# A change to a kernel

A Trainium2 kernel in raw Bass. Each change is traced through the code before it is run; then its result is given, and at the end why.

## The inputs

The reference program's inputs, by name, type and shape:

~~~text
L0_attn_x: float32 [4, 512, 256]
L0_attn_wq: float32 [2048, 256]
L0_attn_wk: float32 [512, 256]
L0_attn_wv: float32 [512, 256]
L0_attn_wo: float32 [256, 2048]
L0_attn_key_weights: float32 [16]
L0_ffn_router_w: float32 [256, 8]
L0_ffn_router_b: float32 [8]
L0_ffn_expert_w: float32 [8, 256, 256]
L0_ffn_expert_b: float32 [8, 256]
L0_ffn_proj_w: float32 [256, 256]
L0_ffn_proj_b: float32 [256]
L0_ffn_norm_w: float32 [256]
~~~

## The kernel

This version passes the check below. Parts that the changes do not touch are left out, as marked.

~~~python
from contextlib import ExitStack
import numpy as np
import concourse.bass as bass
from concourse import mybir
F32 = mybir.dt.float32
F32R = mybir.dt.float32r
U32 = mybir.dt.uint32
ALU = mybir.AluOpType
ACT = mybir.ActivationFunctionType
P = 128
D = 256
C = D // P
BATCH, SEQ = 4, 512
# ... lines 14 to 16 left out
HEADS, KV, HD = 16, 4, 128
G = HEADS // KV
NR = G + 1
# ... lines 20 to 22 left out
QKV = (G + 2) * HD
GW = C * QKV + G * D
COLS = C * E + C * D + E * C
ROWS = 2 * D + 2 * E + HEADS
BIG = 1e30
ROPE_BASE = 10000.0
def step_buffers(ga, gb, gc):
    half = C * (QKV - 2 * HD)
    wb = [gb[:, n * half:(n + 1) * half].rearrange("p (c n) -> p c n", c=C) for n in range(2)]
# ... lines 32 to 34 left out
def ffn_phase(nc, tag, d, shared, step_sems, passed, first, split, out):
    x, ident, z, zh, zl, e_raw, wa_hi, wa_lo, cosT, sinT, ga, gb, gc, vT = shared
    raw_done, vt_done, wb_in, swap_in = step_sems
    with ExitStack() as ctx:
# ... lines 39 to 44 left out
        e_hi, e_lo = sb("e_hi", [P, E, C * D], F32R), sb("e_lo", [P, E, C * D], F32R)
        cols = sb("cols", [P, COLS])
        r_raw = cols[:, 0:C * E].rearrange("p (c e) -> p c e", c=C)
        p_raw = cols[:, C * E:C * E + C * D].rearrange("p (c d) -> p c d", c=C)
        e_bias = cols[:, C * E + C * D:COLS]
        p_hi, p_lo = sb("p_hi", [P, C, D], F32R), sb("p_lo", [P, C, D], F32R)
        r_hl = sb("r_hl", [P, C, P], F32R)
        r_h0 = sb("r_h0", [P, C, P], F32R)
        rows = sb("rows", [P, ROWS])
        p_bias, n_w, r_bias = rows[:, 0:D], rows[:, D:2 * D], rows[:, 2 * D:2 * D + E]
        iota, kw = rows[:, 2 * D + E:2 * D + 2 * E], rows[:, 2 * D + 2 * E:ROWS]
# ... lines 56 to 58 left out
        zres = sb("zres", [P, 2 * BT, D])
# ... lines 60 to 74 left out
        y, sq = sb("y", [P, BT, D]), sb("sq", [P, BT, D])
# ... lines 76 to 79 left out
        if first:
            a_raw, a_hi, a_lo = ga, gb, gc
            wb, raw, swap = step_buffers(ga, gb, gc)
# ... lines 83 to 103 left out
        RING = len(ex_ps)
# ... lines 105 to 111 left out
        LAST = BATCH - 1
        J0 = 0 if first else 1
        def block_of(j):
            return j - BATCH if isinstance(j, int) and j >= BATCH else j
        block = ctx.enter_context(nc.Block())
        @block.sync
        def _(sp):
# ... lines 119 to 135 left out
            for e in range(E):
                if first:
                    sp.dma_start(e_raw[:, e, :], d["expert_w"][e]).then_inc(e_in[e], 16)
                if e == 1:
                    sp.dma_start(rows[:], d["rows"].partition_broadcast(P)).then_inc(rows_in, 16)
# ... lines 141 to 174 left out
        def _(pool):
# ... lines 176 to 183 left out
            def residual(j):
                if first or not (isinstance(j, int) and j == 0):
                    pool.wait_ge(z_done, BT * (j - J0) + BT)
                pool.tensor_tensor(zres[:, bass.ds((j % 2) * BT, BT), :], z[:],
                                   p_bias.unsqueeze(1).to_broadcast([P, BT, D]), ALU.add).then_inc(zres_done, 1)
            def scale_queries(i):
                pool.wait_ge(consts, 2)
                pool.wait_ge(a_in, 16 * i + 16)
                for c in range(C):
                    q = a_raw[:, c * QKV + HD:c * QKV + QKV - HD].rearrange("p (h d) -> p h d", h=G)
                    pool.tensor_tensor(q, q, kw[:, bass.ds(i * G, G)].unsqueeze(2).to_broadcast([P, G, HD]),
# ... lines 195 to 198 left out
            def add_rows(i):
                pool.wait_ge(xn_done, BT * i + BT)
                xb = x[:, bass.ds(i * BT, BT), :]
                pool.tensor_tensor(xb, xb, y[:], ALU.add).then_inc(x_done, 1)
            def body(i, prev, more):
# ... lines 204 to 209 left out
                for j, e in enumerate(SUMS if more else SUMS[:2]):
                    for f in range(C):
# ... lines 212 to 218 left out
                        pool.tensor_tensor(acc[:, f, :], acc[:, f, :], u_ring[n % 4][:], ALU.add).then_inc(acc_done, 1)
# ... lines 220 to 223 left out
                if not more:
                    for f in range(C):
                        e3, e4 = (u_ring[(C * e + f) % 4] for e in (3, 4))
                        pool.wait_ge(mult_done, MULT0 + C * E * i + C * 4 + f + 1)
                        pool.tensor_tensor(e4[:], e4[:], e3[:], ALU.add).then_inc(acc_done, 1)
                    for f in range(C):
# ... lines 230 to 232 left out
                        pool.tensor_tensor(e4[:], e4[:], last5[:, f, :], ALU.add).then_inc(acc_done, 1)
# ... lines 234 to 248 left out
        def _(dve):
            dve.sem_inc(mult_done, MULT0)
            def norm_stats(j):
                b, k = block_of(j), (j - J0) * BT
                if isinstance(j, int) and j >= BATCH:
# ... lines 254 to 260 left out
                dve.tensor_scalar(ve[:], mv[:, :, 1], LN_EPS, None, ALU.add).then_inc(ln_var, 1)
            def norm_rows(j):
                b = block_of(j)
                dve.wait_ge(rstd_done, j - J0 + 1)
                if isinstance(j, int) and j > BATCH:
                    dve.wait_ge(tz_done, C * j)
                elif not isinstance(j, int) or j > 0:
                    dve.wait_ge(zres_done, j)
                for t in range(BT):
                    dve.tensor_scalar(z[:, t, :], x[:, bass.ds(b * BT + t, 1), :], mv[:, t, 0:1], rs[:, t:t + 1],
                                      ALU.subtract, ALU.mult).then_inc(z_done, 1)
            def z_rest(j):
                for c in range(C):
                    dve.wait_ge(zhi_done, C * (j - J0) + c + 1)
                    to = bass.ds(block_of(j) * SEQ, SEQ)
                    dve.tensor_tensor(zl[:, c, to], t_ps[c][:], zh[:, c, to].bitcast(F32), ALU.subtract).then_inc(zlo_done, 1)
            def gating(j):
# ... lines 278 to 280 left out
                dve.tensor_tensor(l0[:], lp[:, :, E:2 * E], r_bias.unsqueeze(1).to_broadcast([P, BT, E]),
                                  ALU.add).then_inc(gate, 1)
                dve.wait_ge(gate, g + 1)
                dve.tensor_tensor(lg[:], lp[:, :, 0:E], l0[:], ALU.add).then_inc(gate, 1)
# ... lines 285 to 288 left out
                dve.tensor_tensor(gap[:].unsqueeze(2), top[:, :, 0:1], top[:, :, 1:2], ALU.subtract).then_inc(gap_done, 1)
# ... lines 290 to 298 left out
                dve.tensor_scalar(w0[:], th[:], 0.5, 0.5, ALU.mult, ALU.add).then_inc(gate, 1)
                dve.tensor_scalar(w1[:], th[:], -0.5, 0.5, ALU.mult, ALU.add).then_inc(gate, 1)
# ... lines 301 to 304 left out
                dve.tensor_tensor(full[:], oh0[:], oh1[:], ALU.add).then_inc(gate, 1)
# ... lines 306 to 309 left out
                dve.tensor_tensor(fw[:, :, E:2 * E], full[:], full_hi[:].bitcast(F32), ALU.subtract).then_inc(fw_done, 1)
            def expert_rest(e):
                dve.wait_ge(e_hi_done, e + 1)
                dve.tensor_tensor(e_lo[:, e, :], e_raw[:, e, :], e_hi[:, e, :].bitcast(F32), ALU.subtract).then_inc(e_lo_done, 1)
            def sum_rest(i):
                for f in range(C):
                    dve.wait_ge(chi_done, C * i + f + 1)
                    dve.tensor_tensor(cl[:, f, :], acc[:, f, :], ch[:, f, :].bitcast(F32), ALU.subtract).then_inc(clo_done, 1)
            def add_sixth(f):
                e6, e7 = s_ring[(C * 6 + f) % 4], s_ring[(C * 7 + f) % 4]
                dve.wait_ge(mult_done, MULT0 + C * E * LAST + C * 7 + f + 1)
                dve.tensor_tensor(e7[:], e7[:], e6[:], ALU.add).then_inc(pair_done, 1)
            def add_middle(f):
# ... lines 323 to 325 left out
                dve.tensor_tensor(e7[:], e7[:], u_ring[(C * 4 + f) % 4][:], ALU.add).then_inc(pair_done, 1)
            def last_rest():
                for f in range(C):
                    dve.wait_ge(chi_done, C * BATCH + f + 1)
                    dve.tensor_tensor(cl_last[:, f, :], s_ring[(C * 7 + f) % 4][:], ch_last[:, f, :].bitcast(F32),
                                      ALU.subtract).then_inc(clo_done, 1)
            def add_last_residual(t):
# ... lines 333 to 336 left out
                dve.tensor_tensor(y[:, t, :], ex_ps[t][:, 0:D], zres[:, (LAST % 2) * BT + t, :], ALU.add).then_inc(yadd_done, 1)
            def add_residual(i, u):
# ... lines 339 to 342 left out
                dve.tensor_tensor(y[:, 2 * u:2 * u + 2, :], w_ps[u][:].rearrange("p (t d) -> p t d", t=2),
                                  zres[:, bass.ds((i % 2) * BT + 2 * u, 2), :], ALU.add).then_inc(yadd_done, 1)
            def mean_square(i):
                dve.wait_ge(sq_done, BT * i + BT)
                dve.tensor_scalar(ms[:], ss[:], 1.0 / D, RMS_EPS, ALU.mult, ALU.add).then_inc(rms, 1)
# ... lines 348 to 352 left out
            def group_rest(i, half):
                part = slice(half * GW // 2, (half + 1) * GW // 2)
                dve.wait_ge(a_hi_done, 2 * i + half + 1)
                dve.tensor_tensor(a_lo[:, part], a_raw[:, part], a_hi[:, part].bitcast(F32), ALU.subtract).then_inc(a_lo_done, 1)
            def body(i, prev, more):
# ... lines 358 to 371 left out
                for e in range(E):
# ... lines 373 to 393 left out
                    if e == 0 and not prev:
# ... lines 395 to 397 left out
                        dve.tensor_tensor(p_lo[:], p_raw, p_hi[:].bitcast(F32), ALU.subtract).then_inc(p_split, 1)
# ... lines 399 to 404 left out
                    if more and e in (5, 7):
                        dve.wait_ge(mult_done, MULT0 + C * E * i + C * e + C)
                        for f in range(C):
                            even, odd = u_ring[(C * (e - 1) + f) % 4], u_ring[(C * e + f) % 4]
                            dve.tensor_tensor(odd[:], odd[:], even[:], ALU.add).then_inc(pair_done, 1)
# ... lines 410 to 426 left out
            dve.tensor_tensor(r_hl[:, :, E:2 * E], r_raw, r_hl[:, :, 0:E].bitcast(F32), ALU.subtract).then_inc(r_split, 1)
# ... lines 428 to 455 left out
            for u in range(2):
                half = slice(2 * u, 2 * u + 2)
                dve.wait_ge(sq_done, BT * LAST + 2 * u + 2)
                dve.tensor_scalar(ms[:, half], ss[:, half], 1.0 / D, RMS_EPS, ALU.mult, ALU.add).then_inc(rms, 1)
            if first:
                z_rest(BATCH + 1)
            for u in range(2):
# ... lines 463 to 467 left out
                xb = x[:, LAST * BT + 2 * u:LAST * BT + 2 * u + 2, :]
                dve.tensor_tensor(xb, xb, y[:, 2 * u:2 * u + 2, :], ALU.add).then_inc(x_done, 1)
        @block.scalar
        def _(act):
            act.sem_inc(silu_done, SILU0)
            def z_lead(j):
                for c in range(C):
                    act.wait_ge(tz_done, C * (j - J0) + c + 1)
                    act.activation(zh[:, c, bass.ds(block_of(j) * SEQ, SEQ)], t_ps[c][:], ACT.Copy).then_inc(zhi_done, 1)
            def logits_out(j):
                act.wait_ge(rout_done, j + 1)
                act.activation(rT[:], t_ps[0][0:2 * E, :], ACT.Copy).then_inc(rT_done, 1)
# ... lines 480 to 482 left out
            def weights_out(j):
                act.wait_ge(tw_done, j + 1)
                act.activation(wT[:], t_ps[0][0:2 * E, :], ACT.Copy).then_inc(wT_done, 1)
            def expert_lead(e):
                if first:
                    act.wait_ge(e_in[e], 16)
                act.activation(e_hi[:, e, :], e_raw[:, e, :], ACT.Copy).then_inc(e_hi_done, 1)
# ... lines 490 to 496 left out
            def sum_lead(i):
                for f in range(C):
                    act.wait_ge(acc_done, ACC * i + (C if isinstance(i, int) and i == LAST else ACC - C) + f + 1)
                    act.activation(ch[:, f, :], acc[:, f, :], ACT.Copy).then_inc(chi_done, 1)
            def last_lead():
                for f in range(C):
                    act.wait_ge(pair_done, PAIRS * LAST + 2 * f + 2)
                    act.activation(ch_last[:, f, :], s_ring[(C * 7 + f) % 4][:], ACT.Copy).then_inc(chi_done, 1)
            def squares(i):
                for t in range(BT):
                    act.wait_ge(yadd_done, 2 * i + (t if isinstance(i, int) and i == LAST else t // 2) + 1)
                    act.activation(sq[:, t, :], y[:, t, :], ACT.Square, accum_out=ss[:, t:t + 1]).then_inc(sq_done, 1)
            def group_lead(i, half):
                if half == 0:
                    act.wait_ge(a_scaled, C * i + C)
                    if not (isinstance(i, int) and i == 0):
                        act.wait_ge(a_out, 32 * i)
                part = slice(half * GW // 2, (half + 1) * GW // 2)
                act.activation(a_hi[:, part], a_raw[:, part], ACT.Copy).then_inc(a_hi_done, 1)
            def step_out(k):
                act.wait_ge(ex_done, C * E * BATCH + k + 1)
                if k < NR:
                    if k == 0:
                        act.wait_ge(a_lo_done, C * KV)
                    act.activation(raw[k], step_ps[k][:], ACT.Copy).then_inc(raw_done, 1)
                else:
                    act.activation(vT[:], step_ps[k][:], ACT.Copy).then_inc(vt_done, 1)
            def body(i, prev, more):
# ... lines 525 to 536 left out
                else:
# ... lines 538 to 544 left out
                    act.activation(p_hi[:], p_raw, ACT.Copy).then_inc(e_hi_done, 1)
# ... lines 546 to 579 left out
        def _(pe):
            def transpose_z(j):
                pe.wait_ge(z_done, BT * (j - J0) + BT)
                if isinstance(j, int) and j > BATCH:
# ... lines 584 to 588 left out
            def router(j):
                if first or not (isinstance(j, int) and j == 0):
# ... lines 591 to 606 left out
            def expert(i, e, chunks=range(C)):
                if isinstance(i, int) and i == 0:
                    pe.wait_ge(e_lo_done, e + 1)
                for f in chunks:
                    n = C * e + f
                    pe.wait_ge(silu_done, C * E * i + n + 1)
                    bank = ex_ps[n % RING][:]
                    b = bass.ds(i * SEQ, SEQ)
                    for c in range(C):
                        w = slice(c * D + f * P, c * D + (f + 1) * P)
                        pe.matmul(bank, e_hi[:, e, w], zh[:, c, b], start=(c == 0), stop=False)
                        pe.matmul(bank, e_hi[:, e, w], zl[:, c, b], start=False, stop=False)
                        r = pe.matmul(bank, e_lo[:, e, w], zh[:, c, b], start=False, stop=(c == C - 1))
# ... lines 620 to 628 left out
            def project(i):
                pe.wait_ge(clo_done, C * i + C)
                for u in range(2):
                    for t in range(2):
                        tok = slice((2 * u + t) * P, (2 * u + t + 1) * P)
                        o = w_ps[u][:, t * D:(t + 1) * D]
                        for f in range(C):
                            pe.matmul(o, ch[:, f, tok], p_hi[:, f, :], start=(f == 0), stop=False)
                            pe.matmul(o, ch[:, f, tok], p_lo[:, f, :], start=False, stop=False)
                            r = pe.matmul(o, cl[:, f, tok], p_hi[:, f, :], start=False, stop=(f == C - 1))
                    r.then_inc(y_done, 1)
            def project_first():
                pe.wait_ge(clo_done, C * LAST + C)
                for t in range(BT):
                    pe.wait_ge(silu_done, C * E * BATCH + t + 1)
                    tok, o = slice(t * P, (t + 1) * P), ex_ps[t][:, 0:D]
                    for f in range(C):
                        pe.matmul(o, ch[:, f, tok], p_hi[:, f, :], start=(f == 0), stop=False)
                        pe.matmul(o, ch[:, f, tok], p_lo[:, f, :], start=False, stop=False)
                        pe.matmul(o, cl[:, f, tok], p_hi[:, f, :], start=False, stop=False)
            def project_rest():
                for f in range(C):
                    pe.wait_ge(clo_done, C * BATCH + f + 1)
                    for t in range(BT):
                        tok, o = slice(t * P, (t + 1) * P), ex_ps[t][:, 0:D]
                        pe.matmul(o, ch_last[:, f, tok], p_hi[:, f, :], start=False, stop=False)
                        pe.matmul(o, ch_last[:, f, tok], p_lo[:, f, :], start=False, stop=False)
                        r = pe.matmul(o, cl_last[:, f, tok], p_hi[:, f, :], start=False, stop=(f == C - 1))
                        if f == C - 1:
                            r.then_inc(y_done, 1)
            def step_project(k):
# ... lines 660 to 663 left out
                (hi, lo), w = ((wa_hi, wa_lo), k) if k < 2 else (wb, k - 2)
                w = slice(w * HD, (w + 1) * HD)
                for c in range(C):
                    pe.matmul(step_ps[k][:], hi[:, c, w], zh[:, c, 0:SEQ], start=(c == 0), stop=False)
                    pe.matmul(step_ps[k][:], hi[:, c, w], zl[:, c, 0:SEQ], start=False, stop=False)
                    r = pe.matmul(step_ps[k][:], lo[:, c, w], zh[:, c, 0:SEQ], start=False, stop=(c == C - 1))
# ... lines 670 to 732 left out
def attention_phase(nc, d, shared, step_sems, passed, split):
    x, ident, z, zh, zl, _, wa_hi, wa_lo, cosT, sinT, ga, gb, gc, vT = shared
    raw_done, vt_done, wb_in, swap_in = step_sems
    wb, raw, swap = step_buffers(ga, gb, gc)
    with ExitStack() as ctx:
        def sb(name, shape, dt=F32):
            return ctx.enter_context(nc.sbuf_tensor(f"at_{name}", shape, dt))
        def ps(name, shape):
            return ctx.enter_context(nc.psum_tensor(f"at_{name}", shape, F32))
        def sem(name):
            return ctx.enter_context(nc.semaphore(f"at_{name}"))
        STEPS = KV * BATCH
        OFF = [P * (i * (i + 1) // 2) for i in range(BT)]
        TRI = OFF[-1] + BT * P
        QT = (3, 2, 0, 1)
        FILL = (((0, 0, 4 * P),), ((1, 0, 3 * P), (3, 3 * P, P)), ((2, 0, 2 * P),))
        NF = len(FILL)
        FCOL, FLEN = (0, SEQ, 2 * SEQ), (SEQ, SEQ, 2 * P)
        mask = sb("mask", [P, SEQ])
        st, mv, ve, rs = sb("st", [P, BT, 6]), sb("mv", [P, 3, BT, 2]), sb("ve", [P, 3, BT]), sb("rs", [P, 3, BT])
        mhalf, warm = sb("mhalf", [P, BT]), sb("warm", [P, BT])
        wa = (wa_hi, wa_lo)
        wo = [sb(f"wo{n}", [P, G, D], F32R) for n in range(2)]
        rot = [sb(f"rot{n}", [P, SEQ]) for n in range(2)]
        kh, kl = sb("kh", [P, 2, SEQ], F32R), sb("kl", [P, 2, SEQ], F32R)
        qh, ql = sb("qh", [P, G, SEQ], F32R), sb("ql", [P, G, SEQ], F32R)
        vh, vl = sb("vh", [P, BT, HD], F32R), sb("vl", [P, BT, HD], F32R)
        sm = [sb(f"sm{n}", [P, TRI]) for n in range(2)]
        pr = [sb(f"pr{n}", [P, TRI]) for n in range(2)]
        low, tot, inv = ([sb(f"{n}{k}", [P, BT]) for k in range(2)] for n in ("low", "tot", "inv"))
        pth = [sb(f"pth{n}", [P, TRI], F32R) for n in range(2)]
        ptl = [sb(f"ptl{n}", [P, TRI], F32R) for n in range(2)]
        oh, ol = sb("oh", [P, G, SEQ], F32R), sb("ol", [P, G, SEQ], F32R)
        pj = [ps(f"pj{n}", [P, SEQ]) for n in range(2)]
        sc = [ps(f"sc{n}", [P, SEQ]) for n in range(3)]
        pt = [ps(f"pt{n}", [P, SEQ]) for n in range(2)]
        o_ps = ps("o", [P, SEQ])
        PLACE = {3: (0, 0), 2: (1, 0), 0: (1, 3 * P), 1: (2, 0)}
        mask_in, wa_in, wo_in = (sem(n) for n in ("mask_in", "wa_in", "wo_in"))
        ln_stats, ln_aggr, ln_var, rstd_done, z_done = (sem(n) for n in ("ln_stats", "ln_aggr", "ln_var", "rstd_done", "z_done"))
        half_set = sem("half_set")
        tz_done, zhi_done, zlo_done = (sem(n) for n in ("tz_done", "zhi_done", "zlo_done"))
        pj_ready, sc_ready, pt_ready, o_ready = (sem(n) for n in ("pj_ready", "sc_ready", "pt_ready", "o_ready"))
        qh_done, vh_done, vl_done = (sem(n) for n in ("qh_done", "vh_done", "vl_done"))
        ex_done, hi_done, lo_done, oh_done, ol_done = (sem(n) for n in ("ex_done", "hi_done", "lo_done", "oh_done", "ol_done"))
        mx_done, inv_done, nm_done, xu_done = (sem(n) for n in ("mx_done", "inv_done", "nm_done", "xu_done"))
        sin_done, sum_done, ql_done, early = (sem(n) for n in ("sin_done", "sum_done", "ql_done", "early"))
        NORMS = ((0, BATCH - 2, pj), (1, BATCH - 1, pj), (2, 0, sc[:2]))
        EARLY = 3
        WA0 = 32
        LO0 = 2
        OL0 = 1
        K, Q0, V, Q1, VT, Q2, Q3 = range(7)
        BANK = {K: 0, Q0: 1, V: 0, Q1: 1, VT: 0, Q2: 1, Q3: 1}
        OUT_BANK = (1, 0)
        QFILL = (K, Q0, Q1, Q2, Q3)
        NEXT = (Q1, V, "W0", "W1", Q2, Q3, "K", "Q0", VT)
        BEFORE = 3
        FULL, BASE = len(NEXT), BEFORE + len(NEXT) - 2
        TAIL = BASE + FULL * (STEPS - 3)
        def proj_fill(t, k):
            if isinstance(t, int) and t == 0:
                return BEFORE
            if k in (K, Q0):
                if isinstance(t, int) and t < 3:
                    return 1 + k if t == 1 else BEFORE + 5 + k
                return BASE + FULL * (t - 3) + 7 + k
            if isinstance(t, int) and t == 1:
                return BEFORE + 1 + [Q1, V, Q2, Q3, None, None, VT].index(k)
            if isinstance(t, int) and t == STEPS - 1 and k == VT:
                return TAIL + FULL - 2
            return BASE + FULL * (t - 2) + 1 + NEXT.index(k)
        def out_fill(s, u):
            if isinstance(s, int) and s >= STEPS - 2:
                return TAIL + FULL - 2 + 2 * (s - (STEPS - 2)) + u + 1
# ... lines 808 to 810 left out
        def _(sp):
# ... lines 812 to 815 left out
            def load_wo(g):
                for n in range(2):
                    sp.dma_start(wo[n][:].rearrange("p h n -> p (h n)").bitcast(F32),
# ... lines 819 to 841 left out
            last = BATCH * (KV - 1)
            swaps(last)
            swaps(last + 1, new_wo=KV - 1)
            with sp.Fori(last + 2, STEPS) as s:
                swaps(s)
        @block.gpsimd
        def _(pool):
            def rest(s, r):
                pool.wait_ge(qh_done, NR * s + r + 1)
                to, lead = ((kl, kh) if r == 0 else (ql, qh))
                k = bass.ds(s % 2, 1) if r == 0 else slice(r - 1, r)
                pool.tensor_tensor(to[:, k, :], rot[r % 2][:].unsqueeze(1), lead[:, k, :].bitcast(F32),
                                   ALU.subtract).then_inc(ql_done, 1)
            def rotate(s, r):
                if r >= 2:
                    pool.wait_ge(ql_done, NR * s + r - 1)
                elif not (isinstance(s, int) and s == 0):
# ... lines 859 to 864 left out
                if isinstance(s, int) and s == 0 and r == EARLY:
                    pool.wait_ge(qh_done, EARLY)
                pool.tensor_tensor(rot[r % 2][:], rot[r % 2][:], swap[r], ALU.add).then_inc(sum_done, 1)
# ... lines 868 to 870 left out
            def rope(s):
                rotate(s, 0)
                for r in range(1, NR):
                    rest(s, r - 1)
# ... lines 875 to 880 left out
            for r in range(EARLY + 1, NR):
                rest(0, r - 1)
# ... lines 883 to 885 left out
            with pool.Fori(1, STEPS) as s:
                rest(s - 1, NR - 1)
                rope(s)
            rest(STEPS - 1, NR - 1)
            rstd(2)
        @block.vector
        def _(dve):
            dve.sem_inc(wa_in, WA0)
            dve.sem_inc(lo_done, LO0)
            dve.sem_inc(ol_done, OL0)
            def norm_stats(k, b, banks):
                if k == 2:
                    dve.wait_ge(xu_done, 2 * (STEPS - BATCH + b + 1))
# ... lines 899 to 904 left out
                dve.tensor_scalar(ve[:, k], mv[:, k, :, 1], LN_EPS, None, ALU.add).then_inc(ln_var, 1)
            def norm_rows(k, b, banks):
                dve.wait_ge(rstd_done, k + 1)
                if k == 1:
                    dve.wait_ge(tz_done, C)
                for t in range(BT):
                    dve.tensor_scalar(z[:, t, :], x[:, b * BT + t, :], mv[:, k, t, 0:1], rs[:, k, t:t + 1],
                                      ALU.subtract, ALU.mult).then_inc(z_done, 1)
            def z_rest(k, b, banks):
                for c in range(C):
                    dve.wait_ge(zhi_done, C * k + c + 1)
                    to = slice(b * SEQ, (b + 1) * SEQ)
                    dve.tensor_tensor(zl[:, c, to], banks[c][:], zh[:, c, to].bitcast(F32), ALU.subtract).then_inc(zlo_done, 1)
            def mask_min(n, h):
                for k, i in enumerate(QT):
                    bank, col = PLACE[i]
                    if k == 0 and not (isinstance(n, int) and n < 2):
                        dve.wait_ge(ex_done, BT * (n - 1)).then_inc(passed, 1)
                    if col == 0:
                        dve.wait_ge(sc_ready, 3 * n + bank + 1).then_inc(passed, 1)
                    w = (i + 1) * P
                    dve.tensor_tensor_reduce(out=sm[h % 2][:, OFF[i]:OFF[i] + w], in0=sc[bank][:, col:col + w],
                                             in1=mask[:, SEQ - w:SEQ], scale=1.0, scalar=3e38, op0=ALU.add, op1=ALU.min,
                                             accum_out=low[h % 2][:, i:i + 1]).then_inc(mx_done, 1)
            def normalise(n, h):
                dve.wait_ge(ex_done, BT * n + BT)
                dve.reciprocal(inv[h % 2][:], tot[h % 2][:]).then_inc(inv_done, 1)
                dve.wait_ge(inv_done, n + 1)
                for i in range(BT):
                    a = pr[h % 2][:, OFF[i]:OFF[i] + (i + 1) * P]
                    dve.tensor_scalar(a, a, inv[h % 2][:, i:i + 1], None, ALU.mult).then_inc(nm_done, 1)
            def prob_rest(n, h, k):
                dve.wait_ge(hi_done, NF * n + k + 1)
                cols = slice(FCOL[k], FCOL[k] + FLEN[k])
                dve.tensor_tensor(ptl[h % 2][:, cols], pt[(NF * h + k) % 2][:, 0:FLEN[k]], pth[h % 2][:, cols].bitcast(F32),
                                  ALU.subtract).then_inc(lo_done, 1)
            def out_rest(n, h):
                dve.wait_ge(oh_done, n + 1)
                dve.tensor_tensor(ol[:, h, :], o_ps[:], oh[:, h, :].bitcast(F32), ALU.subtract).then_inc(ol_done, 1)
            def value_rest(s):
# ... lines 945 to 955 stand in the diff
                    h1, h2 = (h + 1) % G, (h + 2) % G
                    more1, more2 = not last or h + 1 < G, not last or h + 2 < G
                    if more2:
                        mask_min(n + 2, h2)
                    if more1:
                        prob_rest(n + 1, h1, 0)
                        prob_rest(n + 1, h1, 1)
                    if first and h < 2:
                        norm_rows(*NORMS[h])
                    if last and h == 2:
                        norm_rows(*NORMS[2])
                    if more2:
                        normalise(n + 2, h2)
                    if h == 0 and not first:
                        add_output(s - 1)
# ... lines 971 to 978 stand in the diff
                        prob_rest(n + 1, h1, 2)
                    if first and h < 2:
                        z_rest(*NORMS[h])
                    if last and h == 2:
                        z_rest(*NORMS[2])
            def early_cos(r):
                dve.wait_ge(raw_done, r + 1)
                dve.tensor_tensor(rot[r % 2][:], raw[r], cosT[:], ALU.mult).then_inc(early, 1)
            def early_sum(r):
                dve.wait_ge(swap_in[r], 32)
                dve.tensor_tensor(swap[r], swap[r], sinT[:], ALU.mult).then_inc(early, 1)
                dve.wait_ge(early, 2 * r + 2)
                dve.tensor_tensor(rot[r % 2][:], rot[r % 2][:], swap[r], ALU.add).then_inc(sum_done, 1)
            def early_rest(r):
                to, lead = (kl[:, 0, :], kh[:, 0, :]) if r == 0 else (ql[:, r - 1, :], qh[:, r - 1, :])
                dve.wait_ge(qh_done, r + 1)
                dve.tensor_tensor(to, rot[r % 2][:], lead.bitcast(F32), ALU.subtract).then_inc(ql_done, 1)
            early_cos(0)
            early_sum(0)
            early_cos(1)
            early_sum(1)
            early_rest(0)
            early_rest(1)
            dve.wait_ge(ql_done, 1)
            early_cos(2)
            early_sum(2)
            early_rest(2)
            dve.wait_ge(mask_in, 16)
            mask_min(0, 0)
            norm_stats(*NORMS[0])
            normalise(0, 0)
            mask_min(1, 1)
            prob_rest(0, 0, 0)
            prob_rest(0, 0, 1)
            norm_stats(*NORMS[1])
            normalise(1, 1)
            prob_rest(0, 0, 2)
            value_rest(0)
            step(0, True, False)
# ... lines 1018 to 1024 stand in the diff
                for c in range(C):
                    act.wait_ge(tz_done, C * k + c + 1)
                    act.activation(zh[:, c, b * SEQ:(b + 1) * SEQ], banks[c][:], ACT.Copy).then_inc(zhi_done, 1)
            def raw_out(s, r):
                if not (isinstance(s, int) and s == 0):
                    act.wait_ge(sum_done, NR * (s - 1) + r + 1)
                act.wait_ge(pj_ready, proj_fill(s, QFILL[r]))
                act.activation(raw[r], pj[BANK[QFILL[r]]][:], ACT.Copy).then_inc(raw_done, 1)
            def rotated_lead(s, r):
                act.wait_ge(sum_done, NR * s + r + 1)
                to = kh[:, bass.ds(s % 2, 1), :] if r == 0 else qh[:, r - 1:r, :]
                act.activation(to, rot[r % 2][:].unsqueeze(1), ACT.Copy).then_inc(qh_done, 1)
            def value_out(s):
                act.wait_ge(pj_ready, proj_fill(s, V))
                act.activation(vT[:], pj[BANK[V]][:], ACT.Copy).then_inc(vt_done, 1)
            def value_lead(s):
                act.wait_ge(pj_ready, proj_fill(s, VT))
                act.activation(vh[:].rearrange("p t d -> p (t d)"), pj[BANK[VT]][:], ACT.Copy).then_inc(vh_done, 1)
            def exps(n, h, tiles=QT):
                for i in tiles:
                    k = QT.index(i)
                    act.wait_ge(mx_done, BT * n + k + 1)
                    if k == 0 and not (isinstance(n, int) and n < 2):
                        act.wait_ge(pt_ready, NF * (n - 1))
                    cols = slice(OFF[i], OFF[i] + (i + 1) * P)
                    act.activation(pr[h % 2][:, cols], sm[h % 2][:, cols], ACT.Exp, bias=low[h % 2][:, i:i + 1],
                                   scale=-1.0, accum_out=tot[h % 2][:, i:i + 1]).then_inc(ex_done, 1)
            def prob_lead(n, h, k):
                act.wait_ge(pt_ready, NF * n + k + 1)
                cols = slice(FCOL[k], FCOL[k] + FLEN[k])
                act.activation(pth[h % 2][:, cols], pt[(NF * h + k) % 2][:, 0:FLEN[k]], ACT.Copy).then_inc(hi_done, 1)
            def out_lead(n, h):
                act.wait_ge(o_ready, n + 1)
                act.activation(oh[:, h, :], o_ps[:], ACT.Copy).then_inc(oh_done, 1)
            def step(s, first, ahead):
                for h in range(G):
                    n = G * s + h
                    h1, h2 = (h + 1) % G, (h + 2) % G
                    more1, more2 = ahead or h + 1 < G, ahead or h + 2 < G
                    if more2:
                        exps(n + 2, h2, QT[:1])
                    if more1:
                        prob_lead(n + 1, h1, 0)
                    if more2:
                        exps(n + 2, h2, QT[1:2])
                    if more1:
                        prob_lead(n + 1, h1, 1)
                    if h == 0 and ahead:
                        raw_out(s + 1, 2)
                        value_out(s + 1)
                    if more2:
                        exps(n + 2, h2, QT[2:])
                    if h in (1, 2) and ahead:
                        raw_out(s + 1, h + 2)
                    if h == G - 1 and ahead == 2:
                        raw_out(s + 2, 0)
                        raw_out(s + 2, 1)
                    if h == 0 and ahead:
                        rotated_lead(s + 1, 0)
                    if h == 0 and ahead and not first:
                        rotated_lead(s + 1, 1)
                    out_lead(n, h)
                    if h == G - 1 and ahead:
                        value_lead(s + 1)
                    if more1:
                        prob_lead(n + 1, h1, 2)
                    if h > 0 and ahead:
                        rotated_lead(s + 1, h + 1)
                    if first and h < 2:
                        z_lead(*NORMS[h])
                    if first and h == 0:
                        rotated_lead(s + 1, 1)
                    if not ahead and h == 2:
                        z_lead(*NORMS[2])
            act.wait_ge(half_set, 1)
            act.activation(warm[:], mhalf[:], ACT.Exp).then_inc(half_set, 1)
            rotated_lead(0, 0)
            rotated_lead(0, 1)
            raw_out(1, 0)
            raw_out(1, 1)
            rotated_lead(0, 2)
            rotated_lead(0, 3)
            exps(0, 0)
            value_lead(0)
            prob_lead(0, 0, 0)
            prob_lead(0, 0, 1)
            rotated_lead(0, 4)
            exps(1, 1)
            prob_lead(0, 0, 2)
            step(0, True, 2)
            with act.Fori(1, STEPS - 2) as s:
                step(s, False, 2)
            step(STEPS - 2, False, 1)
            step(STEPS - 1, False, 0)
        @block.tensor
        def _(pe):
            def transpose_z(k, b, banks):
# ... lines 1122 to 1126 left out
                if k == 2:
                    pe.wait_ge(mx_done, BT * G * STEPS)
# ... lines 1129 to 1132 left out
            def project(s, fill, col):
                b = bass.ds((s % BATCH) * SEQ, SEQ)
                (hi, lo), col = (wa, col) if col < 2 * HD else (wb, col - 2 * HD)
                w = slice(col, col + HD)
                bank = pj[BANK[fill]][:]
                for c in range(C):
                    pe.matmul(bank, hi[:, c, w], zh[:, c, b], start=(c == 0), stop=False)
                    pe.matmul(bank, hi[:, c, w], zl[:, c, b], start=False, stop=False)
                    r = pe.matmul(bank, lo[:, c, w], zh[:, c, b], start=False, stop=(c == C - 1))
                r.then_inc(pj_ready, 1)
            def key(t):
                pe.wait_ge(wa_in, 32 * (t // BATCH) + WA0)
                if isinstance(t, int) and t == 2:
                    pe.wait_ge(vt_done, 2)
                elif not isinstance(t, int) or t > 2:
                    pe.wait_ge(xu_done, 2 * (t - 3) + 2)
                project(t, K, 0)
            def query(t, h):
                if h == 0 and not (isinstance(t, int) and t == 1):
# ... lines 1152 to 1154 left out
                if h == 2 and not (isinstance(t, int) and t < 2):
                    pe.wait_ge(xu_done, 2 * (t - 2) + 1)
                elif h > 0:
                    pe.wait_ge(raw_done, NR * t + h + 1)
                project(t, (Q0, Q1, Q2, Q3)[h], (h + 1) * HD)
            def value(t):
                pe.wait_ge(vl_done, t)
                project(t, V, (G + 1) * HD)
            def value_T(t, after_key):
# ... lines 1164 to 1166 left out
                elif t > 0:
                    pe.wait_ge(xu_done, 2 * (t - 2) + 2)
                for k in range(BT):
                    r = pe.transpose(pj[BANK[VT]][:, k * P:(k + 1) * P], vT[:, k * P:(k + 1) * P], ident[:])
                r.then_inc(pj_ready, 1)
            def scores(n, s, h):
                pe.wait_ge(ql_done, NR * s + h + 2)
                key_row = bass.ds(s % 2, 1)
                for i in QT:
                    bank, col = PLACE[i]
                    if col == 0 and not (isinstance(n, int) and n == 0):
                        pe.wait_ge(mx_done, BT * (n - 1) + (1, 3, 4)[bank])
                    w = (i + 1) * P
                    o, q = sc[bank][:, col:col + w], slice(i * P, (i + 1) * P)
                    k_hi, k_lo = (k[:, key_row, 0:w].rearrange("p o k -> p (o k)") for k in (kh, kl))
                    pe.matmul(o, qh[:, h, q], k_hi, start=True, stop=False)
                    pe.matmul(o, qh[:, h, q], k_lo, start=False, stop=False)
                    r = pe.matmul(o, ql[:, h, q], k_hi, start=False, stop=True)
                    if i != 2:
                        r.then_inc(sc_ready, 1)
            def transpose_p(n, h, fills):
                for k in fills:
                    if k == 0:
                        pe.wait_ge(nm_done, BT * n + BT)
                    pe.wait_ge(lo_done, NF * n + k + 1)
                    for kt, col, _ in FILL[k]:
                        for i in range(kt, BT):
                            r = pe.transpose(pt[(NF * h + k) % 2][:, col + (i - kt) * P:col + (i - kt + 1) * P],
                                             pr[h % 2][:, OFF[i] + kt * P:OFF[i] + (kt + 1) * P], ident[:])
                    r.then_inc(pt_ready, 1)
            def weigh(n, s, h):
                pe.wait_ge(ol_done, n + 1)
                if h == 0:
                    pe.wait_ge(vl_done, s + 1)
                for k in range(NF):
                    pe.wait_ge(lo_done, LO0 + NF * n + k + 1)
                    for kt, col, w in FILL[k]:
                        o = o_ps[:, kt * P:SEQ]
                        a = slice(FCOL[k] + col, FCOL[k] + col + w)
                        end = k == NF - 1
                        pe.matmul(o, vh[:, kt, :], pth[h % 2][:, a], start=(kt == 0), stop=False)
# ... lines 1208 to 1219 stand in the diff
                        else:
                            pe.wait_ge(vl_done, STEPS)
                    elif u == 0:
                        pe.wait_ge(raw_done, NR * (s + 2) + 3)
                    else:
# ... lines 1225 to 1231 stand in the diff
                            r = pe.matmul(o, ol[:, h, tok], wo[0][:, h, :], start=False, stop=(h == heads[-1]))
                    r.then_inc(pj_ready, 1)
            def step(s, first, ahead):
                for h in range(G):
                    n = G * s + h
                    h1, h2 = (h + 1) % G, (h + 2) % G
                    more1, more2 = ahead or h + 1 < G, ahead or h + 2 < G
                    if more2:
                        scores(n + 2, s if h + 2 < G else s + 1, h2)
                    if more1:
                        transpose_p(n + 1, h1, (0, 1))
                    if h == 0:
                        if ahead:
                            query(s + 1, 1)
                            value(s + 1)
                        if not first:
                            output(s - 1)
                    elif h < G - 1 and ahead:
                        if first:
                            pe.wait_ge(zlo_done, C * h)
                        query(s + 1, h + 1)
                    elif ahead == 2:
# ... lines 1254 to 1261 stand in the diff
                        transpose_p(n + 1, h1, (2,))
                    if first and h < 2:
                        transpose_z(*NORMS[h])
                    if not ahead and h == 2:
                        transpose_z(*NORMS[2])
            key(1)
            query(1, 0)
            scores(0, 0, 0)
            value_T(0, True)
            scores(1, 0, 1)
            transpose_p(0, 0, range(NF))
            step(0, True, 2)
            with pe.Fori(1, STEPS - 2) as s:
                step(s, False, 2)
            step(STEPS - 2, False, 1)
            step(STEPS - 1, False, 0)
            output(STEPS - 1, range(G - 1, G))
def macaron_kernel(nc, d, out):
    with ExitStack() as ctx:
        shared = [ctx.enter_context(nc.sbuf_tensor(name, shape, dt)) for name, shape, dt in (
            ("x", [P, TILES, D], F32),
            ("ident", [P, P], F32),
            ("z", [P, BT, D], F32),
            ("zh", [P, C, TOKENS], F32R),
            ("zl", [P, C, TOKENS], F32R),
            ("e_raw", [P, E, C * D], F32),
            ("wa_hi", [P, C, 2 * HD], F32R),
            ("wa_lo", [P, C, 2 * HD], F32R),
# ... lines 1290 to 1292 left out
            ("gb", [P, GW], F32R),
            ("gc", [P, GW], F32R),
            ("vT", [P, SEQ], F32))]
        step_sems = [ctx.enter_context(nc.semaphore(n)) for n in
                     ("raw_done", "vt_done", "wb_in", *(f"swap_in{r}" for r in range(G + 1)))]
# ... lines 1298 to 1321 left out
def kernel(**inputs):
# ... lines 1323 to 1325 left out
    wq, wk, wv, wo = (a[f"L0_attn_{n}"] for n in ("wq", "wk", "wv", "wo"))
    groups = []
    for g in range(KV):
        rows = np.concatenate([wk[g * HD:(g + 1) * HD], wq[g * G * HD:(g + 1) * G * HD], wv[g * HD:(g + 1) * HD]])
        qkv = rows.T.reshape(C, P, QKV).transpose(1, 0, 2).reshape(P, C * QKV)
        og = wo[:, g * G * HD:(g + 1) * G * HD].T.reshape(G, HD, D).transpose(1, 0, 2).reshape(P, G * D)
        groups.append(np.concatenate([qkv, og], axis=1))
    arrays = {
        "x": a["L0_attn_x"].reshape(TOKENS, D),
        "attn_w": np.stack(groups),
        "cols": np.concatenate([a["L0_ffn_router_w"].reshape(C, P, E).transpose(1, 0, 2).reshape(P, C * E),
                                a["L0_ffn_proj_w"].reshape(C, P, D).transpose(1, 0, 2).reshape(P, C * D),
                                a["L0_ffn_expert_b"].reshape(E * C, P).T], axis=1),
        "rows": np.concatenate([a["L0_ffn_proj_b"], a["L0_ffn_norm_w"], a["L0_ffn_router_b"],
                                np.arange(E, dtype=np.float32), a["L0_attn_key_weights"]]),
        "expert_w": a["L0_ffn_expert_w"].reshape(E, C, P, D).transpose(0, 2, 1, 3).reshape(E, P, C * D),
# ... lines 1342 to 1346 left out
    out = nc.dram_tensor("out_x", (TOKENS, D), F32, kind="ExternalOutput").ap()
# ... lines 1348 to 1350 left out
~~~

## The check

Each version is built for the chip and then run in the instruction-level simulator with its race detector on. The run must end, and the outputs must be finite and agree with the reference within bounds. A version can fail by a data race, a semaphore race, a deadlock, NaN or inf, wrong values, a read of memory that it has not written, or a refusal by the build. The simulator fills memory that was never written with NaN and refuses most reads of bytes that still belong to an earlier tile.

## Change 1, to the kernel above

~~~diff
--- before.py
+++ after.py
@@ -945,11 +945,12 @@
                 dve.wait_ge(vh_done, s + 1)
                 dve.tensor_tensor(vl[:].rearrange("p t d -> p (t d)"), pj[BANK[VT]][:],
                                   vh[:].rearrange("p t d -> p (t d)").bitcast(F32), ALU.subtract).then_inc(vl_done, 1)
-            def add_output(s, part=0):
-                for u in range(2):
+            def add_output(s, halves=(0, 1), part=0):
+                for u in halves:
                     dve.wait_ge(pj_ready, out_fill(s, u) + 2 * part)
                     xb = x[:, bass.ds((s % BATCH) * BT + 2 * u, 2), :]
-                    dve.tensor_tensor(xb, pj[OUT_BANK[u]][:].rearrange("p (t d) -> p t d", t=2), xb, ALU.add).then_inc(xu_done, 1)
+                    rows = pt[u] if part else pj[OUT_BANK[u]]
+                    dve.tensor_tensor(xb, rows[:].rearrange("p (t d) -> p t d", t=2), xb, ALU.add).then_inc(xu_done, 1)
             def step(s, first, last):
                 for h in range(G):
                     n = G * s + h
@@ -971,8 +972,10 @@
                     if last and h == 0:
                         norm_stats(*NORMS[2])
                     if h == G - 1 and last:
-                        add_output(s)
+                        add_output(s, (0,))
                     out_rest(n, h)
+                    if h == G - 1 and last:
+                        add_output(s, (1,))
                     if h == G - 1 and not last:
                         value_rest(s + 1)
                     if more1:
@@ -1018,7 +1021,7 @@
             with dve.Fori(1, STEPS - 1) as s:
                 step(s, False, False)
             step(STEPS - 1, False, True)
-            add_output(STEPS - 1, 1)
+            add_output(STEPS - 1, part=1)
         @block.scalar
         def _(act):
             def z_lead(k, b, banks):
@@ -1208,12 +1211,15 @@
                         pe.matmul(o, vh[:, kt, :], ptl[h % 2][:, a], start=False, stop=False)
                         r = pe.matmul(o, vl[:, kt, :], pth[h % 2][:, a], start=False, stop=end)
                 r.then_inc(o_ready, 1)
-            def output(s, heads=range(G)):
+            def output(s, heads=range(G), halves=(0, 1)):
                 pe.wait_ge(wo_in, 32 * (s // BATCH) + 32)
                 pe.wait_ge(ol_done, OL0 + G * s + heads[-1] + 1)
-                for u in range(2):
-                    if isinstance(s, int) and s == STEPS - 1:
-                        pe.wait_ge(xu_done, 2 * (s if heads[0] else s - 1) + u + 1)
+                for u in halves:
+                    bank = pt[u] if heads[0] else pj[OUT_BANK[u]]
+                    if heads[0]:
+                        pe.wait_ge(lo_done, LO0 + NF * G * STEPS)
+                    elif isinstance(s, int) and s == STEPS - 1:
+                        pe.wait_ge(xu_done, 2 * (s - 1) + u + 1)
                     elif isinstance(s, int) and s == STEPS - 2:
                         if u == 0:
                             pe.wait_ge(raw_done, NR * STEPS)
@@ -1225,7 +1231,7 @@
                         pe.wait_ge(vt_done, s + 3)
                     for t in range(2):
                         tok = slice((2 * u + t) * P, (2 * u + t + 1) * P)
-                        o = pj[OUT_BANK[u]][:, t * D:(t + 1) * D]
+                        o = bank[:, t * D:(t + 1) * D]
                         for h in heads:
                             pe.matmul(o, oh[:, h, tok], wo[0][:, h, :], start=(h == heads[0]), stop=False)
                             pe.matmul(o, oh[:, h, tok], wo[1][:, h, :], start=False, stop=False)
@@ -1254,8 +1260,10 @@
                         key(s + 2)
                         query(s + 2, 0)
                     elif h == G - 1 and not ahead:
-                        output(s, range(G - 1))
+                        output(s, range(G - 1), (0,))
                     weigh(n, s, h)
+                    if h == G - 1 and not ahead:
+                        output(s, range(G - 1), (1,))
                     if h == G - 1 and ahead:
                         value_T(s + 1, ahead == 2)
                     if more1:
~~~

### Trace

1. The diff, hunk by hunk.
 - `add_output` gains `halves`; with `part` set it reads `pt[u]` instead of `pj[OUT_BANK[u]]`. It touches `x`, `pj_ready` and `xu_done`.
 - The last DVE step splits `add_output(s)`: half 0 before `out_rest(n, h)`, half 1 after it.
 - The final call becomes `add_output(STEPS - 1, part=1)`.
 - PE `output` gains `halves`. For `heads[0]` nonzero its bank is `pt[u]`, and its wait becomes `lo_done` in place of `xu_done`.
 - The matmul target becomes `bank[:, t * D:(t + 1) * D]`.
 - The last PE step splits `output(s, range(G - 1))` around `weigh`.

2. Constants: STEPS = 16, G = 4, NF = 3, BT = 4, C = 2, D = 256, OL0 = 1, LO0 = 2. The last step is s = 15, with n = 60 to 63. `pt` and `pj` tiles are [128, 512] fp32, one 2 KiB bank each, so the slices 0:256 and 256:512 fit. The DVE add takes one PSUM input and one SBUF input, which is legal.

3. Do the `pj_ready` counts still match? The PE order is half 0 of heads 0 to 2, then half 1, then the two halves of head 3. `weigh` increments `o_ready`, and the transposes increment `pt_ready` or `tz_done`. The four final `pj_ready` increments therefore keep their order. With B = TAIL + FULL - 2, `out_fill(15, u)` is B + 3 and B + 4, and part 1 waits for B + 5 and B + 6. The numbers agree.

4. Can the split deadlock? PE half 0 waits for `ol_done` >= 1 + 60 + 2 + 1 = 64, which `out_rest(62)` gives, and for `xu_done` >= 2·14 + 0 + 1 = 29. `add_output(14)` at h = 0 brings `xu_done` to 30. `weigh(63)` also needs `ol_done` 64. DVE adds half 0, then `out_rest(63)` waits for `oh_done` 64, which follows `weigh(63)` through ACT's `out_lead`. PE half 1 waits for `xu_done` 30, already reached. The head 3 output waits for `ol_done` 65, from `out_rest(63)`, which DVE reaches before half 1. No cycle appears.

5. Is `pt` free when head 3 writes it? The last transposes, n = 63 and h = 3, use `pt[(9 + k) % 2]`, banks 1, 0, 1. The readers are `prob_lead` on ACT and `prob_rest` on DVE. `prob_rest` waits for `hi_done` first, and its 192 increments plus LO0 make 194. PE waits for `LO0 + NF * G * STEPS` = 194, so both readers have finished. `transpose_z(*NORMS[2])` uses `sc[:2]`, not `pt`. Bank reuse is closed by that wait.

6. Accumulation in `pt`: `start=(h == heads[0])` with heads = (3,) starts each 256-column group afresh. The two groups run one after the other. By the Trainium skill's PSUM page, a start clears bits and not data, so finishing t = 0 before starting t = 1 keeps both results.

7. Which waits left with the changed lines? The old wait was `pe.wait_ge(xu_done, 2 * (s if heads[0] else s - 1) + u + 1)`. For head 3 it waited for 31 and 32. It protected `pj`, which is no longer needed. It also carried a second order: DVE's part 0 write of `x` completes, `xu_done` rises, PE proceeds, `pj_ready` rises, and DVE's part 1 then reads `x`. That second order must now come from elsewhere.

8. Half 0 of `x`, rows `12 + 0 .. 13`: DVE part 0 writes them before `out_rest(63)`. Part 1 waits for B + 5, which follows PE's wait for `ol_done` 65, the completion of `out_rest(63)`. The VectorE queue is strict FIFO and a held pipeline finishes earlier work first; on that reading the completion of the later `out_rest` covers the earlier add. Half 0 is plausibly ordered.

9. Half 1, tiles 14 and 15: DVE issues, after `out_rest(63)`, the add that writes `x[:, 14:16, :]` and raises `xu_done` to 32. Then h = 3 of the last step adds nothing: `more1` is false and the `NORMS[2]` work was at h = 2. Next come part 1 of u = 0, then part 1 of u = 1, which reads and rewrites `x[:, 14:16, :]`. The latter's only wait is `pj_ready` >= B + 6.

10. Does B + 6 imply `xu_done` 32? PE's head 3 output waits for `wo_in`, `ol_done` 65 and `lo_done` 194. `ol_done` 65 comes from the instruction before the half 1 add. B + 6 follows B + 4, but B + 4 is what releases the half 1 add and not its completion. No printed wait asks for `xu_done` 31 or 32 within these instructions: `norm_stats` for k = 2 asks for 2·(12 + 0 + 1) = 26. No semaphore path remains.

11. Is queue order on one engine enough? The Trainium skill's VectorE page says the DRAIN does not make a same-engine read-after-write safe without a semaphore. It also says one intervening DVE op removed the stale read on silicon, and here part 1 of u = 0 lies between. The chip might thus read good bytes. A race detector asks for an ordering, however, and the kernel itself waits in comparable places: `dve.wait_ge(inv_done, n + 1)`, `dve.wait_ge(early, 2 * r + 2)`, and `dve.wait_ge(ql_done, 1)` before `early_cos(2)` reuses `rot[0]`, with `early_rest(1)` already between. The in-place accumulation into `x` at tiles 14 and 15 has no such wait.

12. Remaining places: the default calls `add_output(s - 1)` and `output(s - 1)` keep `pj` and both halves. The `if`/`elif` chain sends s = 14 to its old branches, since `heads[0]` is 0. The name `rows` is local to the attention phase's function. These hold.

13. Weighing: counts, bank reuse and progress hold. The exposed place is DVE's part 1 add for u = 1, which reads `x[:, 14:16, :]` after an earlier DVE write whose `xu_done` increment nobody awaits any longer. The expected first failure is a data race on `x`. The doubt that remains is whether an intervening VectorE instruction counts as ordering for the detector.

Verdict before the run: it fails with a data race (chance of passing: 20 in 100).

### Result

The version failed with a data race.

~~~text
RaceCondition: Single-core race (core 0)
READ(x) without proper synchronization with prior op WRITE(x) which is DVE instruction #1520, but this READ is only synchronized with DVE instructions through #1519.
Prior Instruction I-2986 : DVE TensorTensor wait:S[at_pj_ready]>=138 out=[dt.float32@x_set+3584:[[4096, 128], [1, 512]]] in=[dt.float32@at_pj0_set:[[512, 128], [1, 512]], dt.float32@x_set+3584:[[4096, 128], [1, 512]]] op=AluOpType.add  update:S[at_xu_done]++1
Current Instruction I-2990 : DVE TensorTensor wait:S[at_pj_ready]>=140 out=[dt.float32@x_set+3584:[[4096, 128], [1, 512]]] in=[dt.float32@at_pt1_set:[[512, 128], [1, 512]], dt.float32@x_set+3584:[[4096, 128], [1, 512]]] op=AluOpType.add  update:S[at_xu_done]++1
~~~

## Trying a fix

Steps 9 to 11 found it. I-2986 is the half 1 add, `at_pj_ready` >= 138 (B + 4, B = 134); I-2990 is part 1 for u = 1, >= 140 (B + 6), synchronized only through #1519, short of #1520. Part 1 must await `xu_done` 32; one wait before its loop covers both halves.

~~~diff
--- before.py
+++ after.py
@@ -947,4 +947,6 @@
                                   vh[:].rearrange("p t d -> p (t d)").bitcast(F32), ALU.subtract).then_inc(vl_done, 1)
             def add_output(s, halves=(0, 1), part=0):
+                if part:
+                    dve.wait_ge(xu_done, 2 * s + 2)
                 for u in halves:
                     dve.wait_ge(pj_ready, out_fill(s, u) + 2 * part)
~~~

At s = 15 the wait asks for 32, which needs both part 0 adds complete. The second needs only `pj_ready` 138, which PE gives before head 3, so no cycle appears. The part 1 increments, 33 and 34, come after the wait, so they cannot stand in for a counted one. The bank split stays. The remaining risk is a semaphore race on `pj_ready`, now that PE no longer awaits `xu_done` 31 and 32; queue order on PE should cover it. Chance of passing: 88 in 100.

The patched version passed the check.

The run confirms that one `xu_done` wait for 32 suffices for the checker, and no semaphore race on `pj_ready` appeared; the patched version was not run on a chip. The patch cures the fault. In the forecast, "needs only `pj_ready` 138" is too narrow: that add also stands behind `out_rest(63)`, which awaits `oh_done` 64.

## Why change 1 failed

The rule, from the message: DVE program order alone does not synchronise a read with an earlier DVE write. Before the change, PE's head 3 output awaited `xu_done` 31 and 32 before it raised the counts that release part 1, so the two in-place adds were ordered through PE.

On a chip (not run), the Trainium skill's VectorE page says DRAIN does not make such a read safe, but one intervening DVE op removed the measured staleness. The u = 0 add lies between, so harm is unlikely but not excluded.

The trace in hindsight. The trace's verdict was right. Step 10 decided it, and step 7 had named the lost wait.

One side statement in step 9 is false: "the `NORMS[2]` work was at h = 2". `norm_stats(*NORMS[2])` stands under `if last and h == 0`; on DVE only `norm_rows` and `z_rest` are at h = 2. The conclusion that h = 3 adds nothing still holds.

The result settles the doubt in steps 11 and 13: an intervening DVE add is no ordering for the checker. It also bears out step 8 as far as the checker goes, since the reader is synchronised through the instruction after the half 0 add. The patched version passed, so the check found no second fault behind the first.

To carry over. When a wait is dropped or replaced, for example because its buffer moved to another bank, list every other access it ordered through the chain of semaphores, including two in-place updates of one tensor on one engine.
